# Vision transformer layer with patch embedding, attention and top-2 expert feed-forward

A Trainium2 kernel in raw Bass, and a series of changes to it. Each change is traced through the code, then its result is given.

The kernel embeds patches, runs attention over six groups of up to 111 token rows, routes each token to two of eight experts and adds the expert outputs to `out` by indirect accumulating DMAs. For each expert TensorE gathers token columns through the one-hot `pick`, runs eight `gate_up` steps into banks 0 to 3, and interleaves the previous expert's `down` sums in banks 6 and 7. ScalarE, VectorE and GpSimd split the weights into high and low float32r parts in two alternating buffers, and ScalarE and VectorE form the hidden values and evacuate PSUM. The eight experts run as a first expert, a hardware loop of three trips with two experts each, and a last expert. Explicit semaphores with running counts, some of them seeded by the sync queue, order every engine.

## The inputs

The reference program's inputs, by name, type and shape:

~~~text
x: float32 [16, 96, 96, 3]
cls_tok: float32 [1, 1, 256]
L0_tok_W_proj: float32 [256, 768]
L0_tok_b_proj: float32 [256]
L0_tok_pos_emb: float32 [36, 256]
L0_attn_Wq: float32 [256, 256]
L0_attn_Wk: float32 [256, 256]
L0_attn_Wv: float32 [256, 256]
L0_attn_Wo: float32 [256, 256]
L0_attn_bo: float32 [256]
L0_attn_betas: float32 [1, 4, 1, 1]
L0_attn_mem: float32 [4, 64, 64]
L0_attn_z: float32 [4, 64, 1]
L0_ffn_ln_gamma: float32 [256]
L0_ffn_ln_beta: float32 [256]
L0_ffn_router_w: float32 [8, 256]
L0_ffn_w12: float32 [8, 2048, 256]
L0_ffn_w3: float32 [8, 256, 1024]
~~~

## The kernel

This version passes the check below. Parts that the changes do not touch are left out, as marked.

~~~python
from contextlib import ExitStack
import numpy as np
import concourse.bass as bass
from concourse import mybir
F32 = mybir.dt.float32
F32R = mybir.dt.float32r
BF16 = mybir.dt.bfloat16
U32 = mybir.dt.uint32
ALU = mybir.AluOpType
ACT = mybir.ActivationFunctionType
AX_X = mybir.AxisListType.X
P = 128
D = 256
KD = D // P
IMAGES, SIDE, PATCH, CHANNELS = 16, 96, 16, 3
NPATCH = (SIDE // PATCH) ** 2
S = NPATCH + 1
T = IMAGES * S
KE = PATCH * PATCH * CHANNELS // P
IMG_PER_GROUP = P // S
G_ROWS = IMG_PER_GROUP * S
GROUPS = -(-T // G_ROWS)
ROWS = [min(G_ROWS, T - g * G_ROWS) for g in range(GROUPS)]
HEADS, HD = 4, 64
HALF = T // 2
EXPERTS, TOPK = 8, 2
F = 1024
FC = F // P
CAP = -(-T * TOPK * 5 // (4 * EXPERTS))
CW = 192
TAIL = CW - P
PAIRS = EXPERTS // 2
EPS = 1e-5
W12_PARTS = 4
W12_PART = KD * 2 * F // W12_PARTS
FAR = 4096.0
MASKED = -3.0e38
def vit_tower(nc, xT, wpT, pos_cls, bias_rows, wqkvoT, bo, betas, mem_diag, z4, gamma, beta, routerT, w12T, w3T,
              c_mask, c_before, c_ident, c_slots, c_token, c_base, c_head, out):
    with ExitStack() as ctx:
        def sb(name, shape, dt=F32):
            return ctx.enter_context(nc.sbuf_tensor(name, shape, dt))
        def sem(name):
            return ctx.enter_context(nc.semaphore(name))
        bank = [ctx.enter_context(nc.psum_tensor(f"bank{i}", [P, 512], F32)) for i in range(8)]
        slot_iota = sb("slot_iota", [G_ROWS, CW])
        expert_iota = sb("expert_iota", [G_ROWS, EXPERTS])
        token_info = sb("token_info", [G_ROWS, GROUPS])
        slot_base = sb("slot_base", [P, 2])
        h2 = sb("h2", [P, GROUPS, D])
        xn_hi = sb("xn_hi", [G_ROWS, GROUPS, D], F32R)
        xn_lo = sb("xn_lo", [G_ROWS, GROUPS, D], F32R)
        logits = sb("logits", [G_ROWS, GROUPS, EXPERTS])
        top = sb("top", [G_ROWS, GROUPS, 8])
        top_i = sb("top_i", [G_ROWS, GROUPS, 8], U32)
        top_f = sb("top_f", [G_ROWS, GROUPS, 8])
        hot0 = sb("hot0", [G_ROWS, GROUPS, EXPERTS])
        hot1 = sb("hot1", [G_ROWS, GROUPS, EXPERTS])
        hot = sb("hot", [G_ROWS, GROUPS, EXPERTS])
        place = sb("place", [G_ROWS, EXPERTS, GROUPS])
        gap = sb("gap", [G_ROWS, GROUPS])
        e1 = sb("e1", [G_ROWS, GROUPS])
        p0 = sb("p0", [G_ROWS, GROUPS])
        p1 = sb("p1", [G_ROWS, GROUPS])
        wt = sb("wt", [G_ROWS, EXPERTS, GROUPS])
        wt1 = sb("wt1", [G_ROWS, EXPERTS, GROUPS])
        info = sb("info", [G_ROWS, EXPERTS, GROUPS, 4], F32R)
        w12 = [sb(f"w12_{b}", [P, KD * 2 * F]) for b in range(2)]
        w3 = [sb(f"w3_{b}", [P, FC * D]) for b in range(2)]
        def split_buffers(b):
            return [sb(f"{n}_{b}", [P, size], F32R) for n, size in
                    (("w12_hi", KD * 2 * F), ("w12_lo", KD * 2 * F), ("w3_hi", FC * D), ("w3_lo", FC * D))]
        w_split = [split_buffers(0)]
        dense = ExitStack()
        def sb1(name, shape, dt=F32):
            return dense.enter_context(nc.sbuf_tensor(name, shape, dt))
        ident = sb1("ident", [P, P])
        pos = sb1("pos", [G_ROWS, D])
        bias = sb1("bias", [G_ROWS, D])
        ident_bf = sb1("ident_bf", [G_ROWS, G_ROWS], BF16)
        mask_bf = sb1("mask_bf", [G_ROWS, G_ROWS], BF16)
        mask = sb1("mask", [G_ROWS, G_ROWS])
        before = sb1("before", [G_ROWS, G_ROWS])
        ones = sb1("ones", [G_ROWS, G_ROWS])
        x_flat = sb1("x_flat", [P, GROUPS * KE * G_ROWS])
        x_sb = x_flat[:, :].rearrange("p (g k c) -> p g k c", g=GROUPS, k=KE)
        x_taken = [0]
        def in_x_space(rows, a, b, c):
            start = x_taken[0]
            x_taken[0] += a * b * c
            return x_flat[0:rows, start:start + a * b * c].rearrange("p (a b c) -> p a b c", a=a, b=b)
# ... lines 92 to 119 left out
        psums = sb1("psums", [G_ROWS, GROUPS, HEADS])
        aoT = in_x_space(P, 2, 2, G_ROWS)
        xg = hn
        xn = hn
        xnT = sb1("xnT", [P, 2, KD, G_ROWS])
        stats = sb1("stats", [G_ROWS, GROUPS, 6])
        mv1 = sb1("mv1", [G_ROWS, GROUPS, 2])
        mv2 = sb1("mv2", [G_ROWS, GROUPS, 2])
        var1 = sb1("var1", [G_ROWS, GROUPS])
        var2 = sb1("var2", [G_ROWS, GROUPS])
        rstd1 = sb1("rstd1", [G_ROWS, GROUPS])
        rstd2 = sb1("rstd2", [G_ROWS, GROUPS])
        minus_half = sb1("minus_half", [G_ROWS, 1])
        dense.close()
        w_split.append(split_buffers(1))
        pick = sb("pick", [G_ROWS, GROUPS, CW], F32R)
        xb = sb("xb", [P, KD, 2, CW], F32R)
        hi_lo = sb("hi_lo", [P, 2, CW])
        gate_sum = sb("gate_sum", [P, 2, CW])
        up_sum = sb("up_sum", [P, 4, CW])
        sg = sb("sg", [P, 2, CW])
        hid = sb("hid", [P, 4, CW])
        hid_hi = [sb(f"hid_hi{b}", [P, FC, CW], F32R) for b in range(2)]
        hid_lo = [sb(f"hid_lo{b}", [P, FC, CW], F32R) for b in range(2)]
        slot_raw = [sb(f"slot_raw{b}", [P, 2, 4]) for b in range(2)]
        w_slot = [sb(f"w_slot{b}", [P, 2]) for b in range(2)]
        slot_token = [sb(f"slot_token{b}", [P, 2], U32) for b in range(2)]
        yw = [h2[:, n, :] for n in range(4)]
        in_embed = sem("in_embed")
        in_x = [sem(f"in_x{g}") for g in range(GROUPS)]
        in_ident = sem("in_ident")
        in_pos = sem("in_pos")
        pos_done = sem("pos_done")
        in_attn = sem("in_attn")
        in_ffn = sem("in_ffn")
        consts_set = sem("consts_set")
        embed_done = sem("embed_done")
        h_copied = sem("h_copied")
        h_bo_done = sem("h_bo_done")
        var1_done = sem("var1_done")
        rstd1_done = sem("rstd1_done")
        hn_done = sem("hn_done")
        hnT_in_psum = sem("hnT_in_psum")
        hnT_done = sem("hnT_done")
        v_in_psum = sem("v_in_psum")
        v_done = sem("v_done")
        qk_in_psum = sem("qk_in_psum")
        q_done = sem("q_done")
        k_done = sem("k_done")
        qneg_done = sem("qneg_done")
        qexp_done = sem("qexp_done")
# ... lines 171 to 190 left out
        h2_done = sem("h2_done")
        h2_stored = sem("h2_stored")
        var2_done = sem("var2_done")
        rstd2_done = sem("rstd2_done")
        xn_done = sem("xn_done")
        xn_hi_done = sem("xn_hi_done")
        xn_lo_done = sem("xn_lo_done")
        xnT_in_psum = sem("xnT_in_psum")
        xnT_done = sem("xnT_done")
        logits_in_psum = sem("logits_in_psum")
        logits_read = sem("logits_read")
        hot_done = sem("hot_done")
        count_done = sem("count_done")
        place_done = sem("place_done")
        gap_done = sem("gap_done")
        e1_done = sem("e1_done")
        info_done = sem("info_done")
        dve_step = sem("dve_step")
        w12_in = [sem(f"w12_in{b}") for b in range(2)]
        w3_in = [sem(f"w3_in{b}") for b in range(2)]
        pick_done = sem("pick_done")
        gather_done = sem("gather_done")
        xb_done = sem("xb_done")
        slots_in_psum = sem("slots_in_psum")
        slots_taken = sem("slots_taken")
        slots_done = sem("slots_done")
        gu_done = sem("gu_done")
        hi_lo_out = sem("hi_lo_out")
        silu_done = sem("silu_done")
        w12_hi_done = sem("w12_hi_done")
        w12_lo_done = [sem(f"w12_lo_done_{who}") for who in ("dve", "pool")]
        w3_hi_done = sem("w3_hi_done")
        w3_lo_done = sem("w3_lo_done")
        hid_hi_done = sem("hid_hi_done")
        hid_lo_done = sem("hid_lo_done")
        hid_done = sem("hid_done")
        summed = [sem(f"summed{n}") for n in range(4)]
        y_done = sem("y_done")
        yw_done = [sem(f"yw_done{s}") for s in range(2)]
        yw_free = [sem(f"yw_free{n}") for n in range(4)]
        scattered = [sem(f"scattered{n}") for n in range(4)]
        def cols(g):
            return slice(g * G_ROWS, g * G_ROWS + ROWS[g])
        WIDE = [(m, n) for m in range(2) for n in range(2)]
        def half(n):
            return slice(n * HALF, (n + 1) * HALF)
        S_BANK = ((0, 1), (2, 3))
        PT_BANK = 4
        PV_BANK, WO_BANK = 5, 6
        ROUTER_BANK = 7
        PLACE_BANK = 3
        block = ctx.enter_context(nc.Block())
        @block.sync
        def _(sp):
            for n in range(4):
                sp.sem_inc(summed[n], 1)
                sp.sem_inc(yw_free[n], 1)
            for s in range(2):
                sp.sem_inc(yw_done[s], 1)
            sp.sem_inc(hid_lo_done, 4)
            for g in range(GROUPS):
                sp.dma_start(x_sb[:, g, :, :], xT[g]).then_inc(in_x[g], 16)
                if g == 0:
                    sp.dma_start(pos[:, :], pos_cls).then_inc(in_pos, 16)
                    sp.dma_start(bias[:, :], bias_rows).then_inc(in_pos, 16)
            sp.dma_start(mask[:, :], c_mask).then_inc(in_attn, 16)
            sp.dma_start(bo_b[:, :], bo.partition_broadcast(G_ROWS)).then_inc(in_attn, 16)
            sp.dma_start(gate[:, :], betas.partition_broadcast(G_ROWS)).then_inc(in_attn, 16)
            sp.dma_start(z_sb[:, :, :], z4).then_inc(in_attn, 16)
            sp.dma_start(mem_bd[:, :, :], mem_diag).then_inc(in_attn, 16)
            sp.dma_start(head_rows[:, :, :], c_head).then_inc(in_attn, 16)
            for b in range(2):
                sp.dma_start(w12[b][:, :], w12T[b]).then_inc(w12_in[b], 16)
                sp.dma_start(w3[b][:, :], w3T[b]).then_inc(w3_in[b], 16)
                if b == 0:
                    sp.dma_start(gamma_b[:, :], gamma.partition_broadcast(G_ROWS)).then_inc(in_ffn, 16)
                    sp.dma_start(beta_b[:, :], beta.partition_broadcast(G_ROWS)).then_inc(in_ffn, 16)
                    sp.dma_start(router_sb[:, :, :], routerT).then_inc(in_ffn, 16)
                    sp.dma_start(before[:, :], c_before).then_inc(in_ffn, 16)
                    sp.dma_start(slot_iota[:, :], c_slots.partition_broadcast(G_ROWS)).then_inc(in_ffn, 16)
                    sp.dma_start(expert_iota[:, :], c_slots[0:EXPERTS].partition_broadcast(G_ROWS)).then_inc(in_ffn, 16)
                    sp.dma_start(token_info[:, :], c_token).then_inc(in_ffn, 16)
                    sp.dma_start(slot_base[:, :], c_base).then_inc(in_ffn, 16)
            for g in range(GROUPS):
                sp.wait_ge(h2_done, g + 1)
                sp.dma_start(out[g * G_ROWS:g * G_ROWS + ROWS[g], :], h2[0:ROWS[g], g, :]).then_inc(h2_stored, 16)
            with sp.Fori(1, PAIRS) as i:
                for b in range(2):
                    sp.wait_ge(w12_lo_done[0], 4 * i + 2 * (b + 1) - 4)
                    sp.wait_ge(w12_lo_done[1], 4 * i + 2 * (b + 1) - 4)
                    sp.dma_start(w12[b][:, :], w12T[bass.ds(2 * i + b, 1)].rearrange("o p n -> (o p) n")).then_inc(w12_in[b], 16)
                    sp.wait_ge(w3_lo_done, 2 * i + b + 1 - 2)
                    sp.dma_start(w3[b][:, :], w3T[bass.ds(2 * i + b, 1)].rearrange("o p n -> (o p) n")).then_inc(w3_in[b], 16)
            for n in range(4):
                sp.wait_ge(scattered[n], 16 * PAIRS)
            sp.wait_ge(h2_stored, 16 * GROUPS)
        @block.tensor
        def _(pe):
            E_BANK, T_BANK, V_BANK = (0, 1), (2, 3), (4, 5)
            def embed(g):
                R = ROWS[g]
# ... lines 292 to 300 left out
            def turn_hn(g):
                R = ROWS[g]
# ... lines 303 to 310 left out
            def value(g):
                R = ROWS[g]
# ... lines 313 to 328 left out
            QK_BANK = (0, 1, 6, 7)
# ... lines 330 to 338 left out
            def memory_den():
                pe.wait_ge(v_done, GROUPS)
                for g in range(GROUPS):
                    R = ROWS[g]
                    for m in range(2):
                        if g == 0 or cols(g - 1).stop <= HALF < cols(g).stop:
                            pe.wait_ge(sq_done, (1 if g == 0 else 2) + 2 * m)
                        mm = pe.matmul(bank[4][0:R, g * HEADS:(g + 1) * HEADS], sqT[:, m, cols(g)], z_sb[:, m, :],
                                       start=(m == 0), stop=(m == 1))
                mm.then_inc(den_in_psum, 1)
            def memory_turn():
                pe.wait_ge(den_done, 1)
                for g in range(GROUPS):
                    R = ROWS[g]
# ... lines 353 to 366 left out
            def score(g):
                R = ROWS[g]
# ... lines 369 to 378 left out
            def turn_probs(g):
                R = ROWS[g]
# ... lines 381 to 388 left out
            def attend(g):
                R = ROWS[g]
# ... lines 391 to 398 left out
            def project(g):
                R = ROWS[g]
# ... lines 401 to 407 left out
            def turn_xn(g):
                R = ROWS[g]
# ... lines 410 to 415 left out
            def route(g):
                R = ROWS[g]
# ... lines 418 to 429 left out
            for t in range(GROUPS + 7):
                for lag, stage in ((6, route), (3, turn_probs), (4, project), (5, turn_xn), (0, score), (3, attend)):
                    if 0 <= t - lag < GROUPS and not (stage == score and t - lag < 2):
                        stage(t - lag)
            pe.wait_ge(hot_done, 1)
# ... lines 435 to 443 left out
            def gather(i, b):
                pe.wait_ge(pick_done, 2 * (2 * i + b) + 1)
                for k in range(KD):
                    for part, x in enumerate((xn_hi, xn_lo)):
                        for g in range(GROUPS):
                            if k == 0 and part == 0 and g == GROUPS // 2:
                                pe.wait_ge(pick_done, 2 * (2 * i + b) + 2)
                            R = ROWS[g]
                            mm = pe.matmul(bank[4 + k][:, part * CW:(part + 1) * CW], x[0:R, g, k * P:(k + 1) * P],
                                           pick[0:R, g, :], start=(g == 0), stop=(g == GROUPS - 1))
                    mm.then_inc(gather_done, 1)
            def slot_info(i, b):
                for s in range(2):
                    o = bank[5][:, 2 * CW + 4 * s:2 * CW + 4 * s + 4]
                    for g in range(GROUPS):
                        R = ROWS[g]
                        mm = pe.matmul(o, pick[0:R, g, s * TAIL:s * TAIL + P],
                                       info[0:R, bass.ds(2 * i + b, 1), g, :].rearrange("p o c -> p (o c)"),
                                       start=(g == 0), stop=(g == GROUPS - 1))
                mm.then_inc(slots_in_psum, 1)
            def weights_ready(i, b):
                pe.wait_ge(w12_hi_done, W12_PARTS * (2 * i + b + 1))
                for n in range(2):
                    pe.wait_ge(w12_lo_done[n], W12_PARTS // 2 * (2 * i + b + 1))
            def gate_up(i, b, fc):
                hi, lo = (w.rearrange("p (k f) -> p k f", k=KD) for w in (w_split[b][0][:, :], w_split[b][1][:, :]))
                for part in range(2):
                    n = 2 * (fc % 2) + part
                    pe.wait_ge(summed[n], 4 * (2 * i + b) + fc // 2 + 1)
                    ws = slice(part * F + fc * P, part * F + (fc + 1) * P)
                    both, o = bank[n][:, 0:2 * CW], bank[n][:, 0:CW]
                    for k in range(KD):
                        tokens = xb[:, k, :, :].rearrange("p s c -> p (s c)")
                        if k < KD - 1:
                            pe.matmul(both, hi[:, k, ws], tokens, start=(k == 0), stop=False, skip_group_check=True)
                            pe.matmul(o, lo[:, k, ws], xb[:, k, 0, :], start=False, stop=False, skip_group_check=True)
                        else:
                            pe.matmul(o, lo[:, k, ws], xb[:, k, 0, :], start=False, stop=False, skip_group_check=True)
                            mm = pe.matmul(both, hi[:, k, ws], tokens, start=False, stop=True, skip_group_check=True)
                    mm.then_inc(gu_done, 1)
            def down(e, b, fc, tiles=(0, 1)):
                hi, lo = (w.rearrange("p (f d) -> p f d", f=FC) for w in (w_split[b][2][:, :], w_split[b][3][:, :]))
                if fc == 0:
                    pe.wait_ge(w3_hi_done, e + 1)
                    pe.wait_ge(w3_lo_done, e + 1)
                    for s in tiles:
                        pe.wait_ge(yw_done[s], e + 1)
                pe.wait_ge(hid_hi_done, FC * e + fc + 1)
                pe.wait_ge(hid_lo_done, 4 + FC * e + fc + 1)
                for s in tiles:
                    o = bank[6 + s][:, 0:D]
                    slots = slice(s * TAIL, s * TAIL + P)
                    pe.matmul(o, hid_hi[b][:, fc, slots], hi[:, fc, :], start=(fc == 0), stop=False)
                    pe.matmul(o, hid_hi[b][:, fc, slots], lo[:, fc, :], start=False, stop=False)
                    mm = pe.matmul(o, hid_lo[b][:, fc, slots], hi[:, fc, :], start=False, stop=(fc == FC - 1))
                    if fc == FC - 1:
                        mm.then_inc(y_done, 1)
            def expert(i, b, first=False, last=False):
                pe.wait_ge(xb_done, 2 * (2 * i + b) + 2)
                weights_ready(i, b)
                for fc in range(FC):
                    gate_up(i, b, fc)
                    if fc == 0:
                        slot_info(i, b)
                    if not first and fc % 2 == 1:
                        down(2 * i + b - 1, 1 - b, fc // 2)
                if not last:
                    pe.wait_ge(slots_taken, 2 * i + b + 1)
                    gather(i + b, 1 - b)
                if not first:
                    for fc in range(FC // 2, FC):
                        down(2 * i + b - 1, 1 - b, fc)
            pe.wait_ge(xn_hi_done, GROUPS)
            pe.wait_ge(xn_lo_done, GROUPS)
            gather(0, 0)
            pe.wait_ge(info_done, 1)
            expert(0, 0, first=True)
            with pe.Fori(0, PAIRS - 1) as i:
                expert(i, 1)
                expert(i + 1, 0)
            expert(PAIRS - 1, 1, last=True)
            for s in range(2):
                for fc in range(FC):
                    down(EXPERTS - 1, 1, fc, (s,))
        @block.scalar
        def _(act):
            act.dma_start(wp_sb[:, :, :], wpT).then_inc(in_embed, 16)
            act.dma_start(ident[:, :], c_ident).then_inc(in_ident, 16)
            act.dma_start(w_sb[:, :, :, :], wqkvoT).then_inc(in_attn, 16)
            def copy_hnT(g):
                R = ROWS[g]
                act.wait_ge(hnT_in_psum, g + 1)
                act.activation(hnT[:, :, cols(g)], bank[2 + g % 2][:, 0:2 * P].rearrange("p (k c) -> p k c", k=KD)[:, :, 0:R],
                               ACT.Copy).then_inc(hnT_done, 1)
            def copy_v(g):
                R = ROWS[g]
                act.wait_ge(v_in_psum, g + 1)
                act.activation(v_sb[0:R, g, :], bank[4 + g % 2][0:R, 0:D], ACT.Copy).then_inc(v_done, 1)
            for t in range(GROUPS + 2):
                if 1 <= t <= GROUPS:
                    copy_hnT(t - 1)
                if t >= 2:
                    copy_v(t - 2)
            act.wait_ge(in_attn, 112)
            act.activation(gate[:, :], gate[:, :], ACT.Exp, scale=-1.0).then_inc(gate_exp, 1)
            QK_BANK = (0, 1, 6, 7)
            for n, (m, hf) in enumerate(WIDE):
                act.wait_ge(qk_in_psum, n + 1)
                act.activation(qT[:, m, half(hf)], bank[QK_BANK[n]][:, 0:HALF], ACT.Copy).then_inc(q_done, 1)
# ... lines 553 to 557 left out
            def split_w12(i, b, parts):
                for n in parts:
                    if n == 0:
                        act.wait_ge(w12_in[b], 16 * i + 16)
                    piece = slice(n * W12_PART, (n + 1) * W12_PART)
                    act.activation(w_split[b][0][:, piece], w12[b][:, piece], ACT.Copy).then_inc(w12_hi_done, 1)
            def softmax(t):
                R = ROWS[t]
# ... lines 566 to 572 left out
            def copy_probsT(g):
                R = ROWS[g]
# ... lines 575 to 579 left out
            def split_xn(g):
                R = ROWS[g]
                act.wait_ge(xn_done, g + 1)
                act.activation(xn_hi[0:R, g, :], xn[0:R, g, :], ACT.Copy).then_inc(xn_hi_done, 1)
            def copy_xnT(g):
                R = ROWS[g]
# ... lines 586 to 592 left out
            act.wait_ge(denT_in_psum, 1)
            first = GROUPS // 2 * G_ROWS
            act.activation(denT[:, 0:first], bank[4][0:2 * HEADS, 0:first], ACT.Copy).then_inc(denT_done, 1)
            act.activation(denT[:, first:T], bank[5][0:2 * HEADS, 0:T - first], ACT.Copy).then_inc(denT_done, 1)
            for n in range(len(WIDE)):
                act.wait_ge(mem_in_psum, n + 1)
# ... lines 599 to 601 left out
            for t in range(GROUPS + 7):
                for lag, stage in ((6, split_xn), (1, softmax), (5, copy_xnT), (2, copy_probsT)):
                    if 0 <= t - lag < GROUPS and not (stage == softmax and t - lag < 1):
                        stage(t - lag)
                if t in (2, 3):
                    split_w12(0, 0, (t,))
            act.wait_ge(gap_done, 1)
            act.activation(e1[:, :], gap[:, :], ACT.Exp).then_inc(e1_done, 1)
            W12_STEPS = (0, 2, 4, 6)
            def take_tokens(i, b):
                for k in range(KD):
                    act.wait_ge(gather_done, 2 * (2 * i + b) + k + 1)
                    act.activation(xb[:, k, :, :], bank[4 + k][:, 0:2 * CW].rearrange("p (b c) -> p b c", b=2),
                                   ACT.Copy).then_inc(xb_done, 1)
            def outputs(i, b):
                act.wait_ge(slots_done, 2 * i + b + 1)
                for s in range(2):
                    act.wait_ge(y_done, 2 * (2 * i + b) + s + 1)
                    act.wait_ge(yw_free[2 * b + s], i + 1)
                    act.activation(yw[2 * b + s], bank[6 + s][:, 0:D], ACT.Copy,
                                   scale=w_slot[b][:, s:s + 1]).then_inc(yw_done[s], 1)
            def expert(i, b, first=False, last=False):
                for fc in range(FC + 3):
                    if fc < FC:
                        for part in range(2):
                            n = 2 * (fc % 2) + part
                            act.wait_ge(gu_done, 2 * FC * (2 * i + b) + 2 * fc + part + 1)
                            act.wait_ge(summed[2 * ((fc - 1) % 2) + part], 4 * (2 * i + b) + (fc - 1) // 2 + 2)
                            act.activation(hi_lo[:, part, :], bank[n][:, CW:2 * CW], ACT.Copy).then_inc(hi_lo_out, 1)
                    if fc >= 3:
                        n = fc - 3
                        act.wait_ge(hid_done, FC * (2 * i + b) + n + 1)
                        act.activation(hid_hi[b][:, n, :], hid[:, n % 4, :], ACT.Copy).then_inc(hid_hi_done, 1)
                    if 1 <= fc <= FC:
                        n = fc - 1
                        act.wait_ge(summed[2 * (n % 2)], 4 * (2 * i + b) + n // 2 + 2)
                        act.activation(sg[:, n % 2, :], gate_sum[:, n % 2, :], ACT.Silu).then_inc(silu_done, 1)
                    if not last and fc in W12_STEPS:
                        split_w12(i + b, 1 - b, (W12_STEPS.index(fc),))
                    if not last and fc == FC:
                        take_tokens(i + b, 1 - b)
                if not first:
                    outputs(i + b - 1, 1 - b)
            act.wait_ge(h2_stored, 16 * GROUPS)
            take_tokens(0, 0)
            expert(0, 0, first=True)
            with act.Fori(0, PAIRS - 1) as i:
                expert(i, 1)
                expert(i + 1, 0)
            expert(PAIRS - 1, 1, last=True)
            outputs(PAIRS - 1, 1)
        @block.vector
        def _(dve):
            steps = [0]
            def then(ins):
                steps[0] += 1
                ins.then_inc(dve_step, 1)
                dve.wait_ge(dve_step, steps[0])
            dve.memset(minus_half[:, :], -0.5).then_inc(consts_set, 1)
            dve.memset(ones[:, :], 1.0)
            dve.wait_ge(in_ident, 16)
            dve.tensor_copy(ident_bf[:, :], ident[0:G_ROWS, 0:G_ROWS])
            dve.memset(logits[:, :, :], 0.0)
            dve.memset(top[:, :, :], 0.0)
            dve.memset(top_i[:, :, :], 0)
            dve.memset(den[:, :, :], 1.0)
            dve.memset(hot[:, :, :], 0.0)
            then(dve.memset(info[:, :, :, :].bitcast(F32), 0.0))
            def norm1(g):
                R = ROWS[g]
                dve.wait_ge(rstd1_done, g + 1)
                dve.tensor_scalar(hn[0:R, g, :], h[0:R, g, :], mv1[0:R, g, 0:1], rstd1[0:R, g:g + 1],
                                  ALU.subtract, ALU.mult).then_inc(hn_done, 1)
            for g in range(GROUPS):
                R = ROWS[g]
# ... lines 677 to 699 left out
            def row_max(g):
                R = ROWS[g]
                dve.wait_ge(s_in_psum, g + 1)
                for hh in range(2):
                    max_ins = dve.tensor_reduce(negmax[0:R, g, hh::2], bank[S_BANK[g % 2][hh]][0:R, 0:2 * R].rearrange("p (h c) -> p h c", h=2),
                                                AX_X, ALU.max)
                then(max_ins)
                dve.tensor_scalar(negmax[0:R, g, :], negmax[0:R, g, :], -1.0, None, ALU.mult).then_inc(max_done, 1)
            def memory_den():
                dve.wait_ge(den_in_psum, 1)
                full = (GROUPS - 1) * HEADS
                den2 = den[:, :, :].rearrange("p g h -> p (g h)")
                dve.tensor_scalar(den2[:, 0:full], bank[4][0:G_ROWS, 0:full], 1e-6, None, ALU.add)
                then(dve.tensor_scalar(den2[0:ROWS[-1], full:full + HEADS], bank[4][0:ROWS[-1], full:full + HEADS], 1e-6, None, ALU.add))
                then(dve.reciprocal(den2, den2))
                then(dve.tensor_tensor(den[:, :, :], den[:, :, :], gate[:, :].unsqueeze(1).broadcast_to([G_ROWS, GROUPS, HEADS]), ALU.mult))
                then(dve.tensor_copy(den_split[:, :, 0, :], den[:, :, :]))
                dve.tensor_tensor(den_split[:, :, 1, :], den[:, :, :], den_split[:, :, 0, :].bitcast(F32),
                                  ALU.subtract).then_inc(den_done, 1)
            def memory_part(n, m, hf):
                dve.wait_ge(memgate_done, n + 1)
                dve.tensor_tensor(memT[:, m, half(hf)], bank[6 + n % 2][:, 0:HALF], memgate[:, n % 2, :], ALU.mult).then_inc(mem_done, 1)
            def normalise(g):
                R = ROWS[g]
# ... lines 724 to 728 left out
            def add_memory(g):
                R = ROWS[g]
# ... lines 731 to 737 left out
            def residual(g):
                R = ROWS[g]
# ... lines 740 to 746 left out
            def norm2(g):
                R = ROWS[g]
# ... lines 749 to 755 left out
            def rank(g):
                R = ROWS[g]
# ... lines 758 to 763 left out
            def choices(g0, g1):
                R, gs = ROWS[g0], slice(g0, g1)
                then(dve.tensor_copy(top_f[:, gs, :], top_i[:, gs, :]))
                hots = expert_iota[:, :].unsqueeze(1).broadcast_to([G_ROWS, g1 - g0, EXPERTS])
                dve.tensor_tensor(hot0[:, gs, :], hots, top_f[:, gs, 0:1].broadcast_to([G_ROWS, g1 - g0, EXPERTS]), ALU.is_equal)
                then(dve.tensor_tensor(hot1[:, gs, :], hots, top_f[:, gs, 1:2].broadcast_to([G_ROWS, g1 - g0, EXPERTS]), ALU.is_equal))
                dve.tensor_tensor(hot[0:R, gs, :], hot0[0:R, gs, :], hot1[0:R, gs, :], ALU.add).then_inc(hot_done, 1)
            def split_w12(i, b):
                for n in range(W12_PARTS // 2, W12_PARTS):
                    dve.wait_ge(w12_hi_done, W12_PARTS * (2 * i + b) + n + 1)
                    piece = slice(n * W12_PART, (n + 1) * W12_PART)
                    yield dve.tensor_tensor(w_split[b][1][:, piece], w12[b][:, piece], w_split[b][0][:, piece].bitcast(F32),
                                            ALU.subtract).then_inc(w12_lo_done[0], 1)
            def split_w3(i, b):
                dve.wait_ge(w3_in[b], 16 * i + 16)
                dve.tensor_copy(w_split[b][2][:, :], w3[b][:, :]).then_inc(w3_hi_done, 1)
            def choose(i, b, halves=(0, 1)):
                for part in halves:
                    gs = (slice(0, GROUPS // 2), slice(GROUPS // 2, GROUPS))[part]
                    n = gs.stop - gs.start
                    dve.tensor_tensor(pick[:, gs, :], slot_iota[:, :].unsqueeze(1).broadcast_to([G_ROWS, n, CW]),
                                      place[:, bass.ds(2 * i + b, 1), gs].rearrange("p o g -> p (o g)").unsqueeze(2).broadcast_to([G_ROWS, n, CW]),
                                      ALU.is_equal).then_inc(pick_done, 1)
            memory_den()
            row_max(0)
            row_max(1)
            for n, (m, hf) in enumerate(WIDE):
                memory_part(n, m, hf)
            first_w12 = split_w12(0, 0)
            for t in range(GROUPS + 7):
                for lag, stage in ((5, residual), (4, add_memory), (1, row_max), (6, rank), (5, norm2), (2, normalise)):
                    if 0 <= t - lag < GROUPS and not (stage == row_max and t - lag < 2):
                        stage(t - lag)
                if t in (3, 4):
                    next(first_w12)
                if t == GROUPS + 4:
                    choices(0, GROUPS - 1)
            choices(GROUPS - 1, GROUPS)
            dve.wait_ge(count_done, 1)
            place_gp = place[:, :, :].rearrange("p e g -> p g e")
            then(dve.scalar_tensor_tensor(out=place_gp, in0=bank[PLACE_BANK][0:G_ROWS, 0:GROUPS * EXPERTS].rearrange("p (g e) -> p g e", e=EXPERTS),
                                          scalar=1.0, in1=hot[:, :, :], op0=ALU.add, op1=ALU.mult))
            dve.tensor_scalar(place[:, :, :], place[:, :, :], -1.0, None, ALU.add).then_inc(place_done, 1)
            dve.wait_ge(place_done, 1)
            dve.wait_ge(xn_lo_done, GROUPS)
            choose(0, 0)
            dve.tensor_tensor(gap[:, :], top[:, :, 1], top[:, :, 0], ALU.subtract).then_inc(gap_done, 1)
            dve.wait_ge(e1_done, 1)
            then(dve.tensor_scalar(p0[:, :], e1[:, :], 1.0, 1e-12, ALU.add, ALU.add))
            then(dve.reciprocal(p0[:, :], p0[:, :]))
            then(dve.tensor_tensor(p1[:, :], p0[:, :], e1[:, :], ALU.mult))
            wt_gp = wt[:, :, :].rearrange("p e g -> p g e")
# ... lines 816 to 822 left out
            def take_slots(i, b):
                dve.wait_ge(slots_in_psum, 2 * i + b + 1)
                dve.tensor_copy(slot_raw[b][:, :, :], bank[5][:, 2 * CW:2 * CW + 8].rearrange("p (n c) -> p n c", c=4)).then_inc(slots_taken, 1)
            def slots(i, b):
                dve.wait_ge(yw_free[2 * b + 1], i + 1)
                dve.wait_ge(slots_taken, 2 * i + b + 1)
                dve.tensor_tensor(w_slot[b][:, :], slot_raw[b][:, :, 1], slot_raw[b][:, :, 2], ALU.add)
                dve.tensor_tensor(slot_token[b][:, :], slot_raw[b][:, :, 0], slot_base[:, :], ALU.add).then_inc(slots_done, 1)
            def expert(i, b, first=False, last=False):
                pieces = None if last else split_w12(i + b, 1 - b)
                for fc in range(FC + 4):
                    if 2 <= fc <= FC + 1:
                        n = fc - 2
                        dve.wait_ge(hid_lo_done, FC * (2 * i + b) + n + 1)
                        dve.wait_ge(silu_done, FC * (2 * i + b) + n + 1)
                        dve.wait_ge(summed[2 * (n % 2) + 1], 4 * (2 * i + b) + n // 2 + 2)
                        dve.tensor_tensor(hid[:, n % 4, :], sg[:, n % 2, :], up_sum[:, n % 4, :], ALU.mult).then_inc(hid_done, 1)
                    if fc >= 4:
                        n = fc - 4
                        dve.wait_ge(hid_hi_done, FC * (2 * i + b) + n + 1)
                        dve.tensor_tensor(hid_lo[b][:, n, :], hid[:, n % 4, :], hid_hi[b][:, n, :].bitcast(F32),
                                          ALU.subtract).then_inc(hid_lo_done, 1)
                    if fc < FC:
                        for part, total in enumerate((gate_sum[:, fc % 2, :], up_sum[:, fc % 4, :])):
                            n = 2 * (fc % 2) + part
                            dve.wait_ge(hi_lo_out, 2 * FC * (2 * i + b) + 2 * fc + part + 1)
                            dve.tensor_tensor(total, bank[n][:, 0:CW], hi_lo[:, part, :], ALU.add).then_inc(summed[n], 1)
                    if fc == 1:
                        if not first:
                            dve.wait_ge(yw_done[1], 2 * i + b)
                        split_w3(i, b)
                    if fc == 1:
                        take_slots(i, b)
                    if fc == 4 and not first:
                        slots(i + b - 1, 1 - b)
                    if not last:
                        if fc in (2, 3):
                            choose(i + b, 1 - b, (fc - 2,))
                        if fc in ((5, 7) if first else (FC, FC + 2)):
                            next(pieces)
            expert(0, 0, first=True)
            with dve.Fori(0, PAIRS - 1) as i:
                expert(i, 1)
                expert(i + 1, 0)
            expert(PAIRS - 1, 1, last=True)
            slots(PAIRS - 1, 1)
        @block.gpsimd
        def _(pool):
            pool.wait_ge(in_pos, 32)
            pool.tensor_tensor(pos[:, :], pos[:, :], bias[:, :], ALU.add).then_inc(pos_done, 1)
            pool.wait_ge(consts_set, 1)
            for g in range(GROUPS):
                R = ROWS[g]
                pool.wait_ge(var1_done, g + 1)
                pool.tensor_tensor(rstd1[0:R, g:g + 1], var1[0:R, g:g + 1], minus_half[0:R, :], ALU.pow).then_inc(rstd1_done, 1)
            pool.wait_ge(in_attn, 112)
            for g in range(GROUPS):
                R = ROWS[g]
                pool.wait_ge(hn_done, g + 1)
                pool.tensor_tensor(h[0:R, g, :], h[0:R, g, :], bo_b[0:R, :], ALU.add).then_inc(h_bo_done, 1)
            def split_w12(e, n):
                pool.wait_ge(w12_hi_done, W12_PARTS * e + n + 1)
                piece = slice(n * W12_PART, (n + 1) * W12_PART)
                pool.tensor_tensor(w_split[e % 2][1][:, piece], w12[e % 2][:, piece], w_split[e % 2][0][:, piece].bitcast(F32),
                                   ALU.subtract).then_inc(w12_lo_done[1], 1)
            def split_w3(e):
                pool.wait_ge(w3_hi_done, e + 1)
                pool.tensor_tensor(w_split[e % 2][3][:, :], w3[e % 2][:, :], w_split[e % 2][2][:, :].bitcast(F32),
                                   ALU.subtract).then_inc(w3_lo_done, 1)
            def split_xn(g):
                R = ROWS[g]
                pool.wait_ge(xn_hi_done, g + 1)
                pool.tensor_tensor(xn_lo[0:R, g, :], xn[0:R, g, :], xn_hi[0:R, g, :].bitcast(F32), ALU.subtract).then_inc(xn_lo_done, 1)
            for n in range(W12_PARTS // 2):
                split_w12(0, n)
            for t in range(GROUPS + 1):
                if t < GROUPS:
                    R = ROWS[t]
                    pool.wait_ge(var2_done, t + 1)
                    pool.tensor_tensor(rstd2[0:R, t:t + 1], var2[0:R, t:t + 1], minus_half[0:R, :], ALU.pow).then_inc(rstd2_done, 1)
                if t >= 1:
                    split_xn(t - 1)
            def scatter(e, s):
                n = 2 * (e % 2) + s
                pool.wait_ge(yw_done[s], e + 2)
                pool.indirect_dma_start(out=out, out_offset=bass.IndirectOffsetOnAxis(ap=slot_token[e % 2][:, s:s + 1], axis=0),
                                        in_=yw[n], in_offset=None, bounds_check=T - 1, oob_is_err=False,
                                        compute_op=ALU.add).then_inc(scattered[n], 16)
            def scatter_end(e, s):
                n = 2 * (e % 2) + s
                pool.wait_ge(scattered[n], 16 * (e // 2) + 16)
                pool.sem_inc(yw_free[n], 1)
            pool.wait_ge(h2_stored, 16 * GROUPS)
            for e in range(EXPERTS + 2):
                if e >= 2:
                    scatter(e - 2, 0)
                if e + 1 < EXPERTS:
                    for n in range(W12_PARTS // 2):
                        split_w12(e + 1, n)
                if e >= 2:
                    scatter_end(e - 2, 0)
                    scatter(e - 2, 1)
                if e < EXPERTS:
                    split_w3(e)
                if e >= 2:
                    scatter_end(e - 2, 1)
# ... lines 929 to 942 left out
def kernel(x, cls_tok, L0_tok_W_proj, L0_tok_b_proj, L0_tok_pos_emb, L0_attn_Wq, L0_attn_Wk, L0_attn_Wv, L0_attn_Wo,
# ... lines 944 to 948 left out
    def to_partitions(a, k):
        return a.reshape(k, P, -1).transpose(1, 0, 2)
# ... lines 951 to 964 left out
    arrays = [
        tokens.transpose(0, 3, 2, 1),
        to_partitions(np.asarray(L0_tok_W_proj).T, KE),
        np.tile(image_rows, (IMG_PER_GROUP, 1)),
        np.tile(bias_rows, (IMG_PER_GROUP, 1)),
# ... lines 970 to 973 left out
        np.asarray(L0_ffn_w12).transpose(0, 2, 1).reshape(EXPERTS, KD, P, 2 * F).transpose(0, 2, 1, 3).reshape(EXPERTS, P, -1),
        np.asarray(L0_ffn_w3).transpose(0, 2, 1).reshape(EXPERTS, FC, P, D).transpose(0, 2, 1, 3).reshape(EXPERTS, P, -1),
    ] + _constants()
    nc = bacc.Bacc("TRN2", target_bir_lowering=False, num_devices=1)
    inputs, args = {}, []
    for n, a in enumerate(arrays):
        a = np.ascontiguousarray(a)
        inputs[f"in{n}"] = a
        args.append(nc.dram_tensor(f"in{n}", a.shape, mybir.dt.from_np(a.dtype), kind="ExternalInput").ap())
    args.append(nc.dram_tensor("out", (T, D), F32, kind="ExternalOutput").ap())
# ... lines 984 to 987 left out
~~~

## The check

Each version is built for the chip and then run in the instruction-level simulator with its race detector on. The run must end, and the outputs must be finite and agree with the reference within bounds. A version can fail by a data race (a PSUM bank conflict among them), a semaphore race, a deadlock, NaN or inf, wrong values, a read of memory that it has not written, or a refusal by the build. The simulator fills memory that was never written with NaN and refuses most reads of bytes that still belong to an earlier tile.

## Change 1, to the kernel above

~~~diff
--- before.py
+++ after.py
@@ -508,7 +508,6 @@
                     if not first and fc % 2 == 1:
                         down(2 * i + b - 1, 1 - b, fc // 2)
                 if not last:
-                    pe.wait_ge(slots_taken, 2 * i + b + 1)
                     gather(i + b, 1 - b)
                 if not first:
                     for fc in range(FC // 2, FC):
@@ -522,9 +521,8 @@
                 expert(i, 1)
                 expert(i + 1, 0)
             expert(PAIRS - 1, 1, last=True)
-            for s in range(2):
-                for fc in range(FC):
-                    down(EXPERTS - 1, 1, fc, (s,))
+            for fc in range(FC):
+                down(EXPERTS - 1, 1, fc)
         @block.scalar
         def _(act):
             act.dma_start(wp_sb[:, :, :], wpT).then_inc(in_embed, 16)
~~~

The TensorE wait on `slots_taken` before `gather` is removed, and the closing `down` calls cover both tiles per `fc` instead of one tile after the other. Two things are to be checked: whether `take_slots` has finished reading `bank[5]` before `gather` writes that bank, and whether the closing `down` sums in `bank[6]` and `bank[7]` stay separate and raise `y_done` in the order `outputs` expects.

`take_slots` reads columns 384 to 391 of `bank[5]` at VectorE's step 1 of expert e = `2 * i + b`. `gather` for expert e + 1 writes columns 0 to 383 of that bank, so an order is needed. Before its first matmul into `bank[5]`, `gather` has waited for `pick_done` at 2(e + 1) + 1 and 2(e + 1) + 2. `choose(0, 0)` supplies 2 and each expert but the last adds one at steps 2 and 3, so both counts come from instructions queued behind `take_slots`. The Trainium skill's PSUM page calls VectorE's queue a strict FIFO with attached increments firing on completion, so the read is over.

Each closing `down(EXPERTS - 1, 1, fc)` issues three matmuls into `bank[6]`, then three into `bank[7]`. `start` is set only at `fc == 0`, once per bank, and clears bits in its own bank only. At `fc` 7 `bank[6]` raises `y_done` to 15 and `bank[7]` to 16, in program order. `outputs(PAIRS - 1, 1)` waits for 15 before reading `bank[6]` and for 16 before `bank[7]`, so sums and order hold.

Verdict: it passes the check.

Result: the version passed the check.

## Change 2, to the kernel above

~~~diff
--- before.py
+++ after.py
@@ -505,12 +505,15 @@
                     gate_up(i, b, fc)
                     if fc == 0:
                         slot_info(i, b)
-                    if not first and fc % 2 == 1:
+                    if last and fc < FC // 2:
+                        down(2 * i + b - 1, 1 - b, 2 * fc)
+                        down(2 * i + b - 1, 1 - b, 2 * fc + 1)
+                    elif not first and not last and fc % 2 == 1:
                         down(2 * i + b - 1, 1 - b, fc // 2)
                 if not last:
                     pe.wait_ge(slots_taken, 2 * i + b + 1)
                     gather(i + b, 1 - b)
-                if not first:
+                if not first and not last:
                     for fc in range(FC // 2, FC):
                         down(2 * i + b - 1, 1 - b, fc)
             pe.wait_ge(xn_hi_done, GROUPS)
@@ -640,7 +643,9 @@
                         split_w12(i + b, 1 - b, (W12_STEPS.index(fc),))
                     if not last and fc == FC:
                         take_tokens(i + b, 1 - b)
-                if not first:
+                    if last and fc == 6:
+                        outputs(i + b - 1, 1 - b)
+                if not first and not last:
                     outputs(i + b - 1, 1 - b)
             act.wait_ge(h2_stored, 16 * GROUPS)
             take_tokens(0, 0)
~~~

In the last expert, the previous expert's `down` calls run two per step over the first four steps, and the matching `outputs` moves into the ScalarE loop at step 6. Two things are to be checked: whether `hid_hi`, `hid_lo` and banks 6 and 7 are ready when each earlier `down` runs, and whether `outputs` at step 6 obtains `slots_done`, `y_done` and `yw_free` without a circular wait.

In the last expert, number 7, steps 0 to 3 issue `down` for expert 6 with `2 * fc` and `2 * fc + 1`, which is 0 to 7 once each. Those calls wait for `hid_hi_done` up to 56 and `hid_lo_done` up to 60. ScalarE's step 10 and VectorE's step 11 of expert 6 raise the final counts, and neither needs `gate_up` of expert 7. At `fc == 0` the wait for `yw_done[s]` at 7 is the seed plus the outputs of experts 0 to 5, so banks 6 and 7 have been read. `gate_up` writes banks 0 to 3 and `slot_info` bank 5, leaving both sums alone.

`outputs(3, 0)` at ScalarE's step 6 needs `slots_done` at 7. VectorE raises it at step 4, using ScalarE's work only through step 4. `y_done` 13 and 14 come before `gate_up(4)`, while ScalarE has already waited for `gate_up(6)`. `yw_free[0]` and `yw_free[1]` at 4 come from GpSimd's trip 6, where `scatter(4, s)` needs `yw_done[s]` at 6 from the end of expert 5. Every wait points backwards.

Verdict: it passes the check.

Result: the version passed the check.

## Change 3, on top of change 2

~~~diff
--- before.py
+++ after.py
@@ -643,9 +643,7 @@
                         split_w12(i + b, 1 - b, (W12_STEPS.index(fc),))
                     if not last and fc == FC:
                         take_tokens(i + b, 1 - b)
-                    if last and fc == 6:
-                        outputs(i + b - 1, 1 - b)
-                if not first and not last:
+                if not first:
                     outputs(i + b - 1, 1 - b)
             act.wait_ge(h2_stored, 16 * GROUPS)
             take_tokens(0, 0)
@@ -792,6 +790,7 @@
             memory_den()
             row_max(0)
             row_max(1)
+            split_w3(0, 0)
             for n, (m, hf) in enumerate(WIDE):
                 memory_part(n, m, hf)
             first_w12 = split_w12(0, 0)
@@ -855,10 +854,10 @@
                     if fc == 1:
                         if not first:
                             dve.wait_ge(yw_done[1], 2 * i + b)
-                        split_w3(i, b)
+                            split_w3(i, b)
                     if fc == 1:
                         take_slots(i, b)
-                    if fc == 4 and not first:
+                    if fc == (3 if last else 4) and not first:
                         slots(i + b - 1, 1 - b)
                     if not last:
                         if fc in (2, 3):
~~~

The last expert's `outputs` returns to the end of its ScalarE loop, its `slots` moves to step 3, and expert 0's `split_w3` moves ahead of the `memory_part` calls. Two things are to be checked: whether `w3[0]` has landed and `w_split[0][2]` is free at the early split, with `w3_hi_done` counts unchanged, and whether `slots` at step 3 overwrites `w_slot` and `slot_token` only after their last readers.

The early `split_w3(0, 0)` still begins with `dve.wait_ge(w3_in[b], 16 * i + 16)`, a wait for 16. The sync queue issues that load of `w3[0]` before its first wait, so the copy sees landed data and its wait is always met. `w_split = [split_buffers(0)]` is executed before `dense = ExitStack()`, so `w_split[0][2]` shares no address with a dense buffer. The call adds 1 to `w3_hi_done`. Under `if not first:` experts 1 to 7 add seven more, in order, so count e + 1 still means expert e's high part is written.

`slots(3, 0)` at step 3 writes `w_slot[0]` and `slot_token[0]`, last used for expert 4. It waits for `yw_free[1]` at 4: the seed plus `scatter_end` for experts 0, 2 and 4. GpSimd gives the last only after both expert 4 scatters have completed. Each scatter waited for `yw_done[s]` at 6, after `outputs(2, 0)` read `w_slot[0]`. `slots_taken` at 7 was raised in expert 6. None of these needs work of expert 7, and `outputs` then finds `slots_done` 7 and `y_done` 14.

Verdict: it passes the check.

Result: the version passed the check.

## Change 4, to the kernel above

~~~diff
--- before.py
+++ after.py
@@ -851,7 +851,7 @@
                         if not first:
                             dve.wait_ge(yw_done[1], 2 * i + b)
                         split_w3(i, b)
-                    if fc == 1:
+                    if fc == FC - 1:
                         take_slots(i, b)
                     if fc == 4 and not first:
                         slots(i + b - 1, 1 - b)
~~~

VectorE's `take_slots` moves from step 1 of each expert to step `FC - 1`, after the `choose` calls for the next expert. Two things are to be checked: whether `slot_info` has finished reading `pick` before `choose` rewrites it at step 2, and whether VectorE can reach `take_slots` and raise `slots_taken` without needing work that TensorE issues after its wait on that semaphore.

TensorE issues `slot_info` for expert e right after `gate_up(i, b, 0)`, ahead of `gate_up` 1 and 2. VectorE reaches `choose` at step 2 only behind that step's sums, which wait for `hi_lo_out` at 16e + 5 and 16e + 6. ScalarE raises these after `gu_done` 16e + 5 and 16e + 6, the last matmuls of `gate_up` 2. The Trainium skill's TensorE page has matmuls complete in program order, so every `pick` read of `slot_info` is over when `choose` writes.

TensorE waits for `slots_taken` at e + 1 only after all eight `gate_up` calls and, past expert 0, the first four `down` calls. To reach `take_slots` at step 7, VectorE needs `hi_lo_out` for `gate_up(7)`, `silu_done` at 8e + 6 and `hid_hi_done` at 8e + 4. ScalarE produces these by its step 7, while `take_tokens`, which needs `gather`, comes at its step 8. `slots` at step 4 asks for the previous expert's `slots_taken`, raised at that expert's step 7. The wait is met without `gather`, which still cannot write `bank[5]` until the read is done.

Verdict: it passes the check.

Result: the version passed the check.

## Change 5, to the kernel above

~~~diff
--- before.py
+++ after.py
@@ -500,11 +500,10 @@
                         mm.then_inc(y_done, 1)
             def expert(i, b, first=False, last=False):
                 pe.wait_ge(xb_done, 2 * (2 * i + b) + 2)
+                slot_info(i, b)
                 weights_ready(i, b)
                 for fc in range(FC):
                     gate_up(i, b, fc)
-                    if fc == 0:
-                        slot_info(i, b)
                     if not first and fc % 2 == 1:
                         down(2 * i + b - 1, 1 - b, fc // 2)
                 if not last:
~~~

TensorE's `slot_info` moves from after the first `gate_up` to the start of each expert, between the `xb_done` wait and `weights_ready`. Two things are to be checked: whether `take_tokens` and the previous `take_slots` have finished reading `bank[5]` before `slot_info` writes there, and whether `pick` and `info` hold the current expert's values throughout the moved reads, until `choose` may rewrite `pick`.

`expert` opens with `pe.wait_ge(xb_done, 2 * (2 * i + b) + 2)`. `take_tokens` adds two to `xb_done` per expert, and its second copy reads `bank[5]`, so for expert e the count 2e + 2 means that read is complete. The previous `take_slots` is covered by the wait for `slots_taken` at e, which TensorE passed before `gather` for expert e. `slot_info` therefore meets a bank without readers. Its `start` clears written bits across the bank but leaves data, as the Trainium skill's PSUM page states, and its two groups run one after the other.

`gather` for expert e has already waited for `pick_done` at 2e + 1 and 2e + 2, so `pick` holds expert e's choice. `info` lies behind `pe.wait_ge(info_done, 1)`, ahead of `expert(0, 0, first=True)`, and is indexed by `bass.ds(2 * i + b, 1)`. VectorE's next `choose` is at step 2, behind `take_slots` at step 1, which waits for `slots_in_psum` at e + 1. The last `slot_info` matmul raises that count, so the rewrite follows every read.

Verdict: it passes the check.

Result: the version passed the check.
